# A change to a kernel

A Trainium2 kernel in raw Bass. Each change is traced through the code before it is run; then its result is given, and at the end why.

## The inputs

From the reference program:

~~~python
kernel_name = 'mk_conv_preact_d2_conv_nchw128_r4_5c31e9'
~~~

The reference program's inputs, by name, type and shape:

~~~text
x: float32 [4, 32, 64, 64]
L0_conv_conv_a_w: float32 [16, 32, 3, 3]
L0_conv_conv_a_b: float32 [16]
L0_conv_conv_b_w: float32 [16, 32, 3, 3]
L0_conv_conv_b_b: float32 [16]
L0_conv_bn_a_gamma: float32 [16]
L0_conv_bn_a_beta: float32 [16]
L0_conv_bn_a_mean: float32 [16]
L0_conv_bn_a_var: float32 [16]
L0_conv_bn_b_gamma: float32 [16]
L0_conv_bn_b_beta: float32 [16]
L0_conv_bn_b_mean: float32 [16]
L0_conv_bn_b_var: float32 [16]
L0_conv_att_a_w: float32 [1, 18, 1, 1]
L0_conv_att_a_b: float32 [1]
L0_conv_att_b_w: float32 [1, 18, 1, 1]
L0_conv_att_b_b: float32 [1]
L0_conv_att_bn_a_gamma: float32 [1]
L0_conv_att_bn_a_beta: float32 [1]
L0_conv_att_bn_a_mean: float32 [1]
L0_conv_att_bn_a_var: float32 [1]
L0_conv_att_bn_b_gamma: float32 [1]
L0_conv_att_bn_b_beta: float32 [1]
L0_conv_att_bn_b_mean: float32 [1]
L0_conv_att_bn_b_var: float32 [1]
L0_conv_attn_a_w: float32 [1, 4, 3, 3]
L0_conv_attn_b_w: float32 [1, 4, 3, 3]
L0_conv_scale1: float32 []
L0_conv_scale2: float32 []
L1_conv_offset_w: float32 [18, 32, 3, 3]
L1_conv_offset_b: float32 [18]
L1_conv_mod_w: float32 [9, 32, 3, 3]
L1_conv_mod_b: float32 [9]
L1_conv_weight: float32 [32, 32, 3, 3]
L1_conv_bias: float32 [32]
L1_conv_gamma: float32 [32]
L1_conv_beta: float32 [32]
~~~

## The kernel

This version passes the check below. Parts that the changes do not touch are left out, as marked.

~~~python
import concourse.bass as bass
from concourse import mybir
from contextlib import ExitStack
import numpy as np
B, C, H, W = 4, 32, 64, 64
NPIX = H * W
KK = 9
BR = C // 2
P128 = B * C
PAD_T = 2
XR, XC = H + 6, W + 2
AR = H + 2
CH_ROWS = 8
NCH = H // CH_ROWS
HH = H // 2
NQ = HH // CH_ROWS
NT = B * HH
NOFF = 27
NCOL = B * NOFF
ATT_ROWS = KK * B * 2
POS_ROWS = KK * 4
MAP_ROWS = ATT_ROWS + POS_ROWS
IMLEN = H * AR
NPART = 3
NXP = NPART * B
SELK = NXP * 2 + 2
KW = KK * C
G3 = 3 * C
GW = KK * G3
STEPS = 4
ZPIECE = 10
ZLEAD = 6
ZSLOTS = HH + ZLEAD
MAP_PARTS = ((0, 4, 5), (4, 6, 7), (6, 8, 8))
BR_EPS, ATT_EPS, GN_EPS, BN_EPS = 1e-3, 1e-5, 1e-5, 1e-5
BANK = 512
CREDIT = 4
V_CB, V_GAMMA, V_BETA, V_MEAN, V_VAR, V_ATTW, V_SCALE, V_DBIAS, V_DGAMMA, V_DBETA = range(10)
A_WGH, A_WGW, A_B, A_GAMMA, A_BETA, A_MEAN, A_VAR = range(7)
def conv_deform_kernel(nc, d, scratch, out):
    f32 = mybir.dt.float32
    bf16 = mybir.dt.bfloat16
    ALU = mybir.AluOpType
    ACT = mybir.ActivationFunctionType
    AX = mybir.AxisListType
    ds = bass.ds
    ctx = ExitStack()
    with ctx:
        def sb(name, shape, dt=f32):
            return ctx.enter_context(nc.sbuf_tensor(name, shape, dt))
        def sem(name):
            return ctx.enter_context(nc.semaphore(name))
# ... lines 53 to 73 left out
        dist = sb("dist", [P128, 2, KK * W])
# ... lines 75 to 77 left out
        reach_c = sb("reach_c", [P128, 2])
        reach_i = sb("reach_i", [1, NT], mybir.dt.int32)
        far_code = sb("far_code", [1, 2, 2 * NT])
        tile_code = sb("tile_code", [1, NT])
        next_far = sb("next_far", [1, NT + 1], mybir.dt.int32)
        far_r = sb("far_r", [P128, 1])
        far_w = sb("far_w", [P128, KK])
# ... lines 85 to 121 left out
        ps = ctx.enter_context(nc.psum_tensor("ps", [P128, 8 * BANK], f32))
# ... lines 123 to 157 left out
        hx_zeroed = sem("hx_zeroed")
        hx_ready = sem("hx_ready")
        off_ready = sem("off_ready")
        off_saved = sem("off_saved")
# ... lines 162 to 178 left out
        lead_saved = sem("lead_saved")
        dist_made = sem("dist_made")
        dist_ready = sem("dist_ready")
        g_ready = sem("g_ready")
# ... lines 183 to 209 left out
        def per_tile(ap):
            return ap.rearrange("p (y b k) -> p y b k", y=HH, b=B)
        dist_ps = ps[:, 0:KK * W]
        TAPS = (range(0, BANK // G3), range(BANK // G3, KK))
        def g_ps(u, h):
            at = (2 + 2 * u + h) * BANK
            return ps[:, at:at + len(TAPS[h]) * G3].rearrange("p (k r o) -> p k r o", r=3, o=C)
        tp_ps = ps[0:NPART * B * KK, 4 * BANK:5 * BANK].bitcast(bf16)
        far_ps = ps[:, 2 * BANK:2 * BANK + KW]
        def z_ps(u):
            return ps[:, (6 + u) * BANK:(6 + u) * BANK + KW]
        def pair(row):
            return xpad[:, ds(row, 2, step=HH), :]
        def col(i, n=P128):
            return small[0:n, i:i + 1]
        MV, RSTD, BS, BB, MV2, RSTD2, MVB, SQ, MEANB, DB, VARB, SC, SH, T0, T1 = \
            0, 2, 3, 4, 5, 7, 8, 10, 11, 12, 13, 14, 15, 16, 17
        ROOT_IN, ROOT_OUT, ROOT_TMP = 40, 44, 48
        PX_DMAS = 2 * KK
        NLATE = 2 * B + 5
        LOADS = [(q * CH_ROWS + (ZLEAD if q else 0), (q + 1) * CH_ROWS + ZLEAD) for q in range(NQ)]
        PIECES = [(q * ZPIECE, min((q + 1) * ZPIECE, ZSLOTS)) for q in range(NQ)]
        NORM1 = NCH // 2
        block = ctx.enter_context(nc.Block())
        FAR = H + 2
        FAR1 = 128
        def far_rows(eng, tile, turn):
            tiles, turns, code = (eng.alloc_register(n) for n in ("far_tiles", "far_turn", "far_code"))
            eng.reg_mov(tiles, 0)
            eng.reg_mov(turns, 0)
            eng.reg_load(code, next_far[0:1, 0:1])
            with eng.While(lambda: eng.snap(code, min_val=0, max_val=NT * FAR1) < NT * FAR1):
                now = eng.snap(code, min_val=0, max_val=NT * FAR1 - 1)
                t = eng.snap(now // FAR1, min_val=0, max_val=NT - 1)
                reach_t = eng.snap(now % FAR1, min_val=1, max_val=FAR)
                y, b = eng.snap(t // B, min_val=0, max_val=HH - 1), eng.snap(t % B, min_val=0, max_val=B - 1)
                tile(b, y, eng.snap(tiles, min_val=0, max_val=NT))
                eng.reg_add(tiles, tiles, 1)
                with eng.Fori(1, reach_t + 1) as e:
                    n = eng.snap(turns, min_val=0, max_val=2 * NT * FAR)
                    for i, sign in enumerate((1, -1)):
                        turn(b, y, e + 1, sign, n + i)
                    eng.reg_add(turns, turns, 2)
                eng.reg_load(code, next_far[0:1, ds(t + 1, 1)])
# ... lines 254 to 285 left out
            def store_parts(q):
                sync.wait_ge(xparts_ready, 2 * (q + 1))
                for b in range(B):
                    sync.dma_start(scratch.rearrange("(b q c) f -> b c q f", b=B, q=NPART)
                                   [b, :, :, PIECES[q][0] * P128:PIECES[q][1] * P128],
                                   xparts[b * C:(b + 1) * C, :, PIECES[q][0] * P128:PIECES[q][1] * P128])\
                        .then_inc(xparts_stored, 16)
            def load_piece(b, q):
                f0, f1 = LOADS[q][0] * P128, LOADS[q][1] * P128
                rows = scratch.rearrange("(b r) f -> b r f", b=B)[ds(b, 1), :, f0:f1]\
                    .rearrange("b r f -> (b r) f")
                sync.dma_start(xs_sb[0:NPART * C, f0:f1], rows).then_inc(xs_loaded, 16)
                sync.dma_start(xs_sb[NPART * C:P128, f0:f1], rows[0:C, :]).then_inc(xs_loaded, 16)
            def regroup_offsets(q):
                n = CH_ROWS * W
                sync.wait_ge(px_ready, 16 * (1 + q * PX_DMAS))
                sync.wait_ge(tp_saved, q + 1 + CREDIT)
                for g in range(2):
                    for k in range(KK):
                        sync.dma_start(px[g * NXP:(g + 1) * NXP, k, q * n:(q + 1) * n],
                                       tpart[k * NXP:(k + 1) * NXP,
                                             g * HH * W + q * n:g * HH * W + (q + 1) * n])\
                            .then_inc(px_ready, 16)
# ... lines 309 to 342 left out
            def stage_row(slot, row):
                for dx in range(3):
                    pool.tensor_copy(stage[:, slot, dx, :].rearrange("p (g x) -> p g x", g=2),
                                     pair(row)[:, :, dx:dx + W]).then_inc(row_staged, 1)
# ... lines 347 to 375 left out
        def _(pe):
            pe.wait_ge(norm1, 1)
            pe.wait_ge(w0_loaded, 16 * B)
            def conv_chunk(c, u):
                for t in range(KK):
                    rows = xpad[:, ds(c * CH_ROWS + (PAD_T - 1 + t // 3), CH_ROWS), t % 3:t % 3 + W]
                    mm = pe.matmul(ps[:, u * BANK:(u + 1) * BANK], w0[:, t, :], rows,
                                   start=t == 0, stop=t == KK - 1)
                mm.then_inc(conv_ready, 1)
            def att_chunk(c, u):
                pe.wait_ge(f_ready, c + (1 + CREDIT))
                pe.wait_ge(att_saved, c + (CREDIT - 1))
                pe.matmul(ps[0:B * 2, (2 + u) * BANK:(3 + u) * BANK], attw[:, :],
                          f_sb[:, ds(c * BANK, BANK)], start=True, stop=True).then_inc(att_ready, 1)
            def map_chunk(c, u):
                pe.wait_ge(sig_ready, c + (CREDIT - 1))
                rows = im2col[:, ds(c * (CH_ROWS * AR), CH_ROWS * AR)]\
                    .rearrange("p (r x) -> p r x", x=AR)[:, :, 0:W]
                pe.matmul(ps[:, (4 + u) * BANK:(5 + u) * BANK], mapw[:, :], rows,
                          start=True, stop=True).then_inc(map_ready, 1)
# ... lines 396 to 418 left out
                    map_chunk(c, c % 2)
            pe.wait_ge(late_loaded, 16 * NLATE)
            def conv_quarter(q):
                for u in range(CH_ROWS):
                    rows = q * (3 * CH_ROWS) + u * 3
                    if not (isinstance(rows, int) and rows == 0):
                        pe.wait_ge(row_staged, rows)
                    pe.wait_ge(off_saved, q * CH_ROWS + (u - 4 + CREDIT + 1))
                    for t in range(KK):
                        mm = pe.matmul(ps[:, (u % 4) * BANK:(u % 4) * BANK + NCOL],
                                       stage[:, (u + t // 3 - 1) % 4, t % 3, :],
                                       woff[:, t, :], start=t == 0, stop=t == KK - 1)
                    mm.then_inc(off_ready, 1)
            def parts_quarter(q):
                pe.wait_ge(parts_ready, q + 1)
                pe.wait_ge(tp_saved, q + CREDIT)
                for i in range(CH_ROWS):
                    mm = pe.transpose(tp_ps[:, i * P128:(i + 1) * P128],
                                      parts[:, ds(q * CH_ROWS + i, 1), :, :, :]
                                      .rearrange("p y k q b -> p (y k q b)"), identh[:, :])
                mm.then_inc(tp_ready, 1)
            pe.wait_ge(first_staged, 9)
            conv_quarter(0)
            with pe.Fori(1, NQ) as q:
                conv_quarter(q)
                parts_quarter(q - 1)
            pe.wait_ge(reach_in, NQ)
            pe.transpose(ps[:, 6 * BANK:6 * BANK + P128], reach[:, :], identf[:, :]).then_inc(reach_t, 1)
            parts_quarter(NQ - 1)
            pe.wait_ge(reach_col, 1)
            pe.matmul(ps[0:1, 7 * BANK:7 * BANK + P128], reach_c[:, 1:2], identf[:, :],
                      start=True, stop=True).then_inc(reach_row, 1)
            pe.wait_ge(reach_read, 1)
            def distance(b, y):
                w = sel[:, ds(b, 1), :].rearrange("p a n -> p (a n)")
                first = BANK // W
                for k0, k1 in ((first, KK), (0, first)):
                    mm = pe.matmul(dist_ps[:, k0 * W:k1 * W], w, px[:, k0:k1, ds(y * W, W)],
                                   start=True, stop=True)
                mm.then_inc(dist_made, 1)
            def z_row(n, u):
                for i in range(2):
                    mm = pe.matmul(z_ps(u), xs_sb[:, ds(n * P128, P128)], wzp[:, i, :],
                                   start=i == 0, stop=i == 1)
                return mm
            pe.wait_ge(wzp_ready, 4)
            pe.wait_ge(px_ready, 16 * (1 + PX_DMAS))
            distance(0, 0)
            pe.wait_ge(dist_ready, 2)
            distance(0, 1)
            with pe.Fori(0, B) as b:
                pe.wait_ge(xs_loaded, b * (32 * NQ) + 32)
                pe.wait_ge(zrow_saved, b * HH + CREDIT)
                for j in range(ZLEAD):
                    if j >= 2:
                        pe.wait_ge(lead_saved, b * ZLEAD + (j - 1))
                    z_row(j, j % 2).then_inc(lead_made, 1)
                with pe.Fori(0, NQ) as q:
                    pe.wait_ge(lead_saved, b * ZLEAD + ZLEAD)
                    pe.wait_ge(xs_loaded, b * (32 * NQ) + (q * 32 + 32))
                    pe.wait_ge(px_ready, ((q + 1) % NQ) * (16 * PX_DMAS) + 16 * (1 + PX_DMAS))
                    with pe.Fori(q * (CH_ROWS // STEPS), (q + 1) * (CH_ROWS // STEPS)) as iy:
                        y = pe.snap(iy * STEPS, min_val=0, max_val=HH - STEPS)
                        y4 = pe.snap((y + STEPS) % HH, min_val=0, max_val=HH - STEPS)
                        b4 = pe.snap(b + (y + STEPS) // HH, min_val=0, max_val=B)
                        turn = [pe.snap(b * HH + y + (i + 3), min_val=3, max_val=NT + 3)
                                for i in range(STEPS)]
                        for i in range(STEPS):
                            u = i % 2
                            pe.wait_ge(dist_ready, turn[i])
                            if i + 2 < STEPS:
                                distance(b, y + (i + 2))
                            else:
                                distance(b4, y4 + (i + 2 - STEPS))
                            pe.wait_ge(zrow_saved, turn[i])
                            z_row(y + (ZLEAD + i), u).then_inc(zrow_made, 1)
                            pe.wait_ge(hx_ready, turn[i])
                            pe.wait_ge(g_used, turn[i])
                            for h in range(2):
                                for j, k in enumerate(TAPS[h]):
                                    mm = pe.matmul(g_ps(u, h)[:, j, :, :], hx[:, u, k, :],
                                                   z_sb[:, ds(y + (i + k // 3), 3), k * C:(k + 1) * C],
                                                   start=True, stop=True)
                            mm.then_inc(g_ready, 1)
            def far_tile(b, y, n):
                pe.wait_ge(dist_ready, n + (NT + 3))
                distance(b, y)
            def far_turn(b, y, row, sign, n):
                pe.wait_ge(far_staged, n * 6 + 6)
                for ky in range(3):
                    s = slice(ky * 3 * C, (ky + 1) * 3 * C)
                    mm = pe.matmul(z_ps(0)[:, s], far_x[:, ky, :],
                                   wz[:, ds(b, 1), s], start=True, stop=True)
                mm.then_inc(far_zmade, 1)
                pe.wait_ge(far_zsaved, n + 1)
                pe.wait_ge(far_used, n + CREDIT)
                for k in range(KK):
                    mm = pe.matmul(far_ps[:, k * C:(k + 1) * C], hx[:, 0, k, :],
                                   far_z[:, k * C:(k + 1) * C], start=True, stop=True)
                mm.then_inc(far_made, 1)
            pe.wait_ge(acc_ready, NT)
            pe.wait_ge(px_ready, 16 * (1 + NQ * PX_DMAS))
            far_rows(pe, far_tile, far_turn)
            pe.wait_ge(acc_final, 1)
            pe.wait_ge(dist_ready, NT + 3)
            for c in range(NCH):
                if c >= 2:
                    pe.wait_ge(outt_saved, c - 1)
                for i in range(4):
                    mm = pe.transpose(ps[:, (c % 2) * BANK + i * P128:(c % 2) * BANK + (i + 1) * P128],
                                      acc[:, 4 * c + i, :, :].rearrange("p b o -> p (b o)"), identf[:, :])
                mm.then_inc(outt_made, 1)
            pe.wait_ge(bst_ready, 1)
            pe.matmul(ps[:, 2 * BANK:2 * BANK + 1], avg4[:, :], col(MVB), start=True, stop=True)\
                .then_inc(bmean_ready, 1)
            pe.wait_ge(bvar_in, 1)
            pe.matmul(ps[:, 3 * BANK:3 * BANK + 1], avg4[:, :], col(SQ), start=True, stop=True)\
                .then_inc(bvar_ready, 1)
        @block.scalar
        def _(act):
            act.wait_ge(warm_in, 1)
            act.activation(warm[:, 1:2], warm[:, 0:1], ACT.Sqrt).then_inc(warmed, 1)
            act.dma_start(vec[:, :], d["vec"]).then_inc(params_loaded, 16)
            act.dma_start(attm[:, :], d["attm"]).then_inc(params_loaded, 16)
            act.dma_start(attp[:, :, :], d["attp"]).then_inc(map_loaded, 16)
            act.dma_start(attt[:, :, :], d["attt"]).then_inc(map_loaded, 16)
            act.dma_start(rowm[:, :], d["rowm"]).then_inc(map_loaded, 16)
            act.dma_start(blkm[:, :, :], d["blkm"]).then_inc(map_loaded, 16)
            act.dma_start(tile_code[:, :], d["tcode"]).then_inc(map_loaded, 16)
            def root(i, n=P128, w=1):
                act.wait_ge(root_in, i + 1)
                act.activation(small[0:n, ROOT_OUT:ROOT_OUT + w], small[0:n, ROOT_IN:ROOT_IN + w],
                               ACT.Sqrt).then_inc(root_done, 1)
            root(0)
            root(1)
            root(2, MAP_ROWS, 2)
            act.activation(warm[:, 2:3], warm[:, 0:1], ACT.Sigmoid).then_inc(warmed, 1)
            act.wait_ge(bn0_ready, 1)
            def save_branches(c, u):
                act.wait_ge(conv_ready, c + 1)
                act.activation(f_sb[:, ds(c * BANK, BANK)], ps[:, u * BANK:(u + 1) * BANK],
                               ACT.Identity, bias=col(BB), scale=col(BS)).then_inc(f_ready, 1)
            def sigmoid_map(c, u):
                act.wait_ge(map_ready, c + 1)
                act.wait_ge(sig_used, c + (CREDIT - 1))
                act.activation(sig[:, u, :], ps[:, (4 + u) * BANK:(5 + u) * BANK], ACT.Sigmoid)\
                    .then_inc(sig_ready, 1)
            with act.Fori(0, NCH // 2 - 1) as ic:
                for u in range(2):
                    save_branches(ic * 2 + u, u)
            save_branches(NCH - 2, 0)
            for c in range(MAP_PARTS[0][1]):
                sigmoid_map(c, c % 2)
            save_branches(NCH - 1, 1)
            for c in range(MAP_PARTS[0][1], NCH):
                sigmoid_map(c, c % 2)
            act.activation(warm[:, 3:4], warm[:, 0:1], ACT.Sqrt).then_inc(warmed, 1)
            root(3)
            act.activation(warm[:, 4:5], warm[:, 0:1], ACT.Sigmoid).then_inc(warmed, 1)
            act.wait_ge(rbias_ready, 3)
            with act.Fori(0, NQ) as q:
                rows = ds(q * CH_ROWS, CH_ROWS)
                act.wait_ge(off_saved, q * CH_ROWS + (CH_ROWS + CREDIT))
                act.activation(mod_v[:, rows], mod_v[:, rows], ACT.Sigmoid).then_inc(mod_ready, 1)
                for r in range(3):
                    act.activation(per_tile(hy[:, r, :])[:, rows], oy_v[:, rows], ACT.Abs,
                                   bias=rbias[:, r:r + 1]).then_inc(hya_ready, 1)
                act.wait_ge(tp_ready, q + 1)
                dst = tpart[0:NPART * B * KK, :].rearrange("p (g y x) -> p g y x", g=2, x=W)
                act.activation(dst[:, :, rows, :], tp_ps.rearrange("p (y g x) -> p g y x", y=CH_ROWS, g=2),
                               ACT.Copy).then_inc(tp_saved, 1)
            def distance(u):
                act.activation(dist[:, u, :], dist_ps, ACT.Abs).then_inc(dist_ready, 1)
            def weights(u):
                for g in range(2):
                    s = slice(g * W, (g + 1) * W)
                    relu = act.activation(hx[s, u, :, s],
                                          dist[s, u, :].rearrange("p (k x) -> p k x", k=KK),
                                          ACT.Relu, bias=rbias[s, 0:1], scale=-1.0)
                relu.then_inc(hx_ready, 1)
            act.wait_ge(hx_zeroed, 1)
            act.wait_ge(dist_made, 1)
            distance(0)
            act.wait_ge(dist_ready, 2)
            weights(0)
            act.wait_ge(dist_made, 2)
            distance(1)
            with act.Fori(0, B) as b:
                act.wait_ge(xparts_stored, 16 * B * (NQ - 1))
                for j in range(ZLEAD):
                    act.wait_ge(lead_made, b * ZLEAD + (j + 1))
                    act.activation(z_sb[:, j, :], z_ps(j % 2), ACT.Copy).then_inc(lead_saved, 1)
                with act.Fori(0, NQ) as q:
                    act.wait_ge(xparts_stored, (q + (NQ - 1)) // NQ * (16 * B) + 16 * B * (NQ - 1))
                    with act.Fori(q * (CH_ROWS // STEPS), (q + 1) * (CH_ROWS // STEPS)) as iy:
                        y = act.snap(iy * STEPS, min_val=0, max_val=HH - STEPS)
                        turn = [act.snap(b * HH + y + (i + 3), min_val=3, max_val=NT + 3)
                                for i in range(STEPS)]
                        for i in range(STEPS):
                            u = i % 2
                            act.wait_ge(dist_ready, turn[i])
                            act.wait_ge(g_ready, turn[i])
                            weights(1 - u)
                            act.wait_ge(zrow_made, turn[i])
                            act.activation(z_sb[:, ds(y + (ZLEAD + i), 1), :], z_ps(u), ACT.Copy)\
                                .then_inc(zrow_saved, 1)
                            act.wait_ge(dist_made, turn[i])
                            distance(u)
            def far_tile(b, y, n):
                act.wait_ge(dist_made, n + (NT + 3))
                act.activation(dist[:, 0, :], dist_ps, ACT.Abs).then_inc(dist_ready, 1)
                act.wait_ge(dist_ready, n + (NT + 4))
                for g in range(2):
                    s = slice(g * W, (g + 1) * W)
                    relu = act.activation(hx[s, 0, :, s],
                                          dist[s, 0, :].rearrange("p (k x) -> p k x", k=KK),
                                          ACT.Relu, bias=rbias[s, 0:1], scale=-1.0)
                relu.then_inc(hx_ready, 1)
            def far_turn(b, y, row, sign, n):
                act.wait_ge(far_zmade, n + (1 + CREDIT))
                act.activation(far_z[:, :], z_ps(0), ACT.Copy).then_inc(far_zsaved, 1)
            act.wait_ge(reach_ready, 2)
            far_rows(act, far_tile, far_turn)
            act.activation(warm[:, 5:6], warm[:, 0:1], ACT.Sqrt).then_inc(warmed, 1)
            for c in range(NCH):
                act.wait_ge(outt_made, c + 1)
                dst = out_t.rearrange("p (g y x) -> p g y x", g=2, x=W)
                act.activation(dst[:, :, 4 * c:4 * c + 4, :],
                               ps[:, (c % 2) * BANK:(c % 2 + 1) * BANK]
                               .rearrange("p (y g x) -> p g y x", y=4, g=2),
                               ACT.Identity, bias=vec[:, V_DBIAS:V_DBIAS + 1]).then_inc(outt_saved, 1)
            root(4)
            act.wait_ge(bnc_ready, 1)
            for c in range(NCH):
                act.activation(out_t[:, c * BANK:(c + 1) * BANK], out_t[:, c * BANK:(c + 1) * BANK],
                               ACT.Relu, bias=col(SH), scale=col(SC)).then_inc(relu_ready, 1)
        @block.vector
        def _(vector):
            links = 0
            roots = 0
            def chain(ins):
                nonlocal links
                links += 1
                ins.then_inc(vchain, 1)
                vector.wait_ge(vchain, links)
            def rstd(dst, var, eps):
                nonlocal roots
                n, w = dst.shape
                v, r, t = (small[0:n, i:i + w] for i in (ROOT_IN, ROOT_OUT, ROOT_TMP))
                vector.tensor_scalar(v, var, eps, None, ALU.add).then_inc(root_in, 1)
                roots += 1
                vector.wait_ge(root_done, roots)
                chain(vector.reciprocal(dst, r))
                chain(vector.tensor_tensor(t, dst, dst, ALU.mult))
                chain(vector.scalar_tensor_tensor(t, t, -0.5, v, ALU.mult, ALU.mult))
                chain(vector.scalar_tensor_tensor(dst, t, 1.5, dst, ALU.add, ALU.mult))
            vector.memset(warm[:, :], 1.0).then_inc(warm_in, 1)
            for s_ in (far_zmade, far_used, f_ready, att_saved, sig_ready, sig_used, off_ready, off_saved, tp_saved,
                       zrow_saved, g_used):
                vector.sem_inc(s_, CREDIT)
            for s_, n in ((dist_ready, 1), (hx_ready, 2), (zrow_made, 2), (g_ready, 3)):
                vector.sem_inc(s_, n)
            for r in range(3):
                vector.memset(rbias[:, r:r + 1], 1.0 - r).then_inc(rbias_ready, 1)
            for c in range(NCH):
                if c % 2 == 0:
                    vector.wait_ge(x_loaded[c // 2], 16)
                vector.bn_stats(stats[:, c, :], x_sb[:, c * BANK:(c + 1) * BANK]).then_inc(st_ready, 1)
            vector.wait_ge(st_ready, NCH)
            chain(vector.bn_aggr(small[:, MV:MV + 2], stats[:, :, :]))
            rstd(col(RSTD), col(MV + 1), GN_EPS)
            vector.wait_ge(xpad_zeroed, 1)
            inner = xpad[:, PAD_T:PAD_T + H, 1:1 + W]
            x3 = x_sb[:, :].rearrange("p (y x) -> p y x", y=H)
            ends = [0] + [min((2 * i + 3) * CH_ROWS + 1, H) for i in range(NORM1)]
            for r0, r1 in zip(ends[:-1], ends[1:]):
                vector.tensor_scalar(inner[:, r0:r1, :], x3[:, r0:r1, :], col(MV), col(RSTD),
                                     ALU.subtract, ALU.mult).then_inc(norm1, 1)
            vector.wait_ge(params_loaded, 32)
            p_ = lambda i: vec[:, i:i + 1]
            rstd(col(BS), p_(V_VAR), BR_EPS)
            chain(vector.tensor_tensor(col(BS), col(BS), p_(V_GAMMA), ALU.mult))
            chain(vector.tensor_tensor(col(BB), p_(V_CB), p_(V_MEAN), ALU.subtract))
            vector.scalar_tensor_tensor(col(BB), col(BB), col(BS), p_(V_BETA), ALU.mult, ALU.add)\
                .then_inc(bn0_ready, 1)
            vector.tensor_scalar(attw[:, :], attm[:, :], p_(V_ATTW), None, ALU.mult)\
                .then_inc(attw_ready, 1)
            vector.wait_ge(map_loaded, 80)
            R = MAP_ROWS
            a_ = lambda i: attp[:, i, :]
            t0, t1 = small[0:R, T0:T0 + 2], small[0:R, T1:T1 + 2]
            s_att, u_ = small[0:R, 21:23], small[0:R, 23:25]
            M_ATT, M_GH, M_GW, M_PR, M_ONE = (rowm[:, i:i + 1] for i in range(5))
            rstd(s_att, a_(A_VAR), ATT_EPS)
            chain(vector.tensor_tensor(s_att, s_att, a_(A_GAMMA), ALU.mult))
            chain(vector.tensor_tensor(t0, a_(A_B), a_(A_MEAN), ALU.subtract))
            chain(vector.tensor_scalar(u_, t0, M_ONE, M_ATT, ALU.mult, ALU.add))
            chain(vector.scalar_tensor_tensor(u_, a_(A_WGH), M_GH, u_, ALU.mult, ALU.add))
            chain(vector.scalar_tensor_tensor(u_, a_(A_WGW), M_GW, u_, ALU.mult, ALU.add))
            chain(vector.tensor_tensor(u_, u_, s_att, ALU.mult))
            chain(vector.scalar_tensor_tensor(u_, a_(A_BETA), M_ONE, u_, ALU.mult, ALU.add))
            chain(vector.tensor_tensor(u_, u_, attt[:, 0, :], ALU.mult))
            chain(vector.tensor_scalar(t1, attt[:, 1, :], M_GH, None, ALU.mult))
            chain(vector.scalar_tensor_tensor(t1, attt[:, 1, :], M_GW, t1, ALU.mult, ALU.add))
            chain(vector.scalar_tensor_tensor(t1, attt[:, 1, :], M_PR, t1, ALU.mult, ALU.add))
            chain(vector.tensor_tensor(u_, u_, t1, ALU.add))
            chain(vector.tensor_scalar(mapw[:, :], blkm[:, 0, :], small[0:R, 23:24], None, ALU.mult))
            vector.scalar_tensor_tensor(mapw[:, :], blkm[:, 1, :], small[0:R, 24:25], mapw[:, :],
                                        ALU.mult, ALU.add).then_inc(mapw_ready, 1)
            vector.wait_ge(wz_loaded, 16 * 4)
            wzq = [wz_parts[:, i, :] for i in range(3)]
            chain(vector.tensor_copy(wzq[0], wz_rep))
            chain(vector.tensor_tensor(wz_rest, wz_rep, wzq[0], ALU.subtract))
            chain(vector.tensor_copy(wzq[1], wz_rest))
            chain(vector.tensor_tensor(wzq[2], wz_rest, wzq[1], ALU.subtract))
            chain(vector.memset(wzp[:, 1, :], 0.0))
            for i, group, part in ((0, slice(0, 3 * C), 0), (0, slice(3 * C, 4 * C), 1),
                                   (1, slice(0, C), 2), (1, slice(C, 2 * C), 1)):
                vector.tensor_copy(wzp[group, i, :], wz_parts[group, part, :]).then_inc(wzp_ready, 1)
            vector.wait_ge(attpad_zeroed, 1)
            att3 = attpad.rearrange("p (r x) -> p r x", x=AR)
            def save_att(c, u):
                vector.wait_ge(att_ready, c + 1)
                vector.tensor_copy(att3[:, ds(c * CH_ROWS + 1, CH_ROWS), 1:1 + W],
                                   ps[0:B * 2, (2 + u) * BANK:(3 + u) * BANK]
                                   .rearrange("p (r x) -> p r x", x=W)).then_inc(att_saved, 1)
            def add_branches(c):
                xs = [x_sb[:, (c + u) * BANK:(c + u + 1) * BANK] for u in range(2)]
                for u in range(2):
                    vector.wait_ge(sig_ready, c + u + 1 + CREDIT)
                    vector.scalar_tensor_tensor(prod[:, u, 0:BANK], sig[:, u, :], p_(V_SCALE),
                                                f_sb[:, (c + u) * BANK:(c + u + 1) * BANK],
                                                ALU.mult, ALU.mult).then_inc(sig_used, 1)
                for u in range(2):
                    vector.wait_ge(sig_used, c + u + 1 + CREDIT)
                    vector.tensor_tensor(xs[u], prod[:, u, 0:BANK], xs[u], ALU.add).then_inc(x1_ready, 1)
                for u in range(2):
                    vector.wait_ge(x1_ready, c + u + 1)
                    vector.bn_stats(stats[:, c + u, :], xs[u]).then_inc(st_ready, 1)
            with vector.Fori(0, NCH // 2 - 1) as ic:
                for u in range(2):
                    save_att(ic * 2 + u, u)
            add_branches(0)
            save_att(NCH - 2, 0)
            add_branches(2)
            save_att(NCH - 1, 1)
            for c in range(MAP_PARTS[0][1], NCH, 2):
                add_branches(c)
            vector.wait_ge(st_ready, 2 * NCH)
            chain(vector.bn_aggr(small[:, MV2:MV2 + 2], stats[:, :, :]))
            rstd(col(RSTD2), col(MV2 + 1), GN_EPS)
            pieces2 = ((0, CH_ROWS), (HH - 1, HH + CH_ROWS), (CH_ROWS, HH - 1), (HH + CH_ROWS, H))
            for i, (r0, r1) in enumerate(pieces2):
                vector.tensor_scalar(inner[:, r0:r1, :], x3[:, r0:r1, :], col(MV2),
                                     col(RSTD2), ALU.subtract, ALU.mult).then_inc(norm2, 1)
                if i == 1:
                    vector.wait_ge(norm2, 2)
                    for slot, row in ((3, PAD_T - 1), (0, PAD_T), (1, PAD_T + 1)):
                        for dx in range(3):
                            vector.tensor_copy(stage[:, slot, dx, :].rearrange("p (g x) -> p g x", g=2),
                                               pair(row)[:, :, dx:dx + W]).then_inc(first_staged, 1)
            vector.wait_ge(late_loaded, 16 * NLATE)
            links_q = 6
            def link(ins, q, n):
                ins.then_inc(quarter_link, 1)
                vector.wait_ge(quarter_link, q * links_q + (n + 1))
            def split_rows(q, step):
                n = PIECES[q][1] - PIECES[q][0] if isinstance(q, int) else ZPIECE
                src = [xpad[:, ds(q * ZPIECE + g * HH, n), 1:1 + W] for g in range(2)]
                rest = xrest[:, 0:n * P128].rearrange("p (n g x) -> p g n x", g=2, x=W)
                dst = [xparts[:, i, ds(q * (ZPIECE * P128), n * P128)]
                       .rearrange("p (n g x) -> p g n x", g=2, x=W) for i in range(NPART)]
                if step > 0:
                    vector.wait_ge(split, q * 6 + 2 * step)
                for g in range(2):
                    if step == 0:
                        vector.tensor_copy(dst[0][:, g], src[g]).then_inc(split, 1)
                    elif step == 1:
                        vector.tensor_tensor(rest[:, g], src[g], dst[0][:, g], ALU.subtract).then_inc(split, 1)
                    elif step == 2:
                        vector.tensor_copy(dst[1][:, g], rest[:, g]).then_inc(split, 1)
                    else:
                        vector.tensor_tensor(dst[2][:, g], rest[:, g], dst[1][:, g],
                                             ALU.subtract).then_inc(xparts_ready, 1)
            def offsets(q):
                y = q * CH_ROWS
                for u in range(CH_ROWS):
                    vector.wait_ge(off_ready, y + (u + 1 + CREDIT))
                    vector.tensor_tensor(offs[:, ds(y + u, 1), :],
                                         ps[:, (u % 4) * BANK:(u % 4) * BANK + NCOL],
                                         offb[:, :], ALU.add).then_inc(off_saved, 1)
                    if u % 2 == 0:
                        split_rows(q, u // 2)
                vector.wait_ge(off_saved, y + (CH_ROWS + CREDIT))
                rows = ds(y, CH_ROWS)
                vector.tensor_reduce(reach[:, :].rearrange("p (y b) -> p y b", b=B)[:, rows],
                                     oy_v[:, rows], AX.X, ALU.max,
                                     apply_absolute_value=True).then_inc(reach_in, 1)
                rest = hyt[:, 0:CH_ROWS * B * KK].rearrange("p (y b k) -> p y b k", y=CH_ROWS, b=B)
                part = [parts[:, rows, :, i, :].rearrange("p y k b -> p y b k") for i in range(NPART)]
                link(vector.tensor_copy(part[0], ox_v[:, rows]), q, 0)
                link(vector.tensor_tensor(rest, ox_v[:, rows], part[0], ALU.subtract), q, 1)
                link(vector.tensor_copy(part[1], rest), q, 2)
                vector.tensor_tensor(part[2], rest, part[1], ALU.subtract).then_inc(parts_ready, 1)
            def vertical_weights(q):
                rows = ds(q * CH_ROWS, CH_ROWS)
                vector.wait_ge(mod_ready, q + 1)
                for r in range(3):
                    hyr = per_tile(hy[:, r, :])[:, rows]
                    vector.wait_ge(hya_ready, q * 3 + (r + 1))
                    link(vector.tensor_scalar(hyr, hyr, -1.0, 0.0, ALU.add, ALU.min), q, 3 + r)
                    vector.scalar_tensor_tensor(hyr, hyr, -2.0, mod_v[:, rows], ALU.mult, ALU.mult)\
                        .then_inc(hy_ready, 1)
# ... lines 832 to 844 left out
            vector.wait_ge(reach_read, 1)
            chain(vector.tensor_copy(far_code[:, 1, 0:NT], reach_i[:, :]))
            chain(vector.memset(far_code[:, 0, :], float(FAR1 * NT)))
            chain(vector.tensor_tensor(tile_code[:, :], tile_code[:, :], far_code[:, 1, 0:NT], ALU.add))
            chain(vector.scalar_tensor_tensor(far_code[:, 0, 0:NT], far_code[:, 1, 0:NT], 1.0,
                                              tile_code[:, :], ALU.min, ALU.mult))
            chain(vector.tensor_scalar(far_code[:, 0, 0:NT], far_code[:, 0, 0:NT], float(FAR1 * NT),
                                       None, ALU.add))
            chain(vector.memset(far_code[:, 1, NT:2 * NT], float(FAR1 * NT)))
            for i in range(7):
                a_, b_ = far_code[:, i % 2, :], far_code[:, 1 - i % 2, :]
                chain(vector.tensor_tensor(b_[:, 0:NT], a_[:, 0:NT], a_[:, 1 << i:NT + (1 << i)], ALU.min))
            vector.tensor_copy(next_far[:, :], far_code[:, 1, 0:NT + 1]).then_inc(reach_ready, 2)
            vector.wait_ge(hy_ready, NQ * 3)
            with vector.Fori(0, B) as b:
# ... lines 860 to 875 left out
            def far_tile(b, y, n):
                vector.memset(far_r[:, :], 1.0).then_inc(far_turns, 1)
# ... lines 878 to 906 left out
            vector.wait_ge(reach_ready, 2)
            vector.wait_ge(acc_ready, NT)
            far_rows(vector, far_tile, far_turn)
            vector.drain().then_inc(acc_final, 1)
# ... lines 911 to 935 left out
def _lay_out(i):
# ... lines 937 to 940 left out
    def bf(v):
        return (np.ascontiguousarray(v, f).view(np.uint32) >> 16).astype(np.uint16)
# ... lines 943 to 951 left out
    d["vec"] = np.tile(np.stack(cols, 1), (B, 1))
    ow, ob = L1("offset_w"), L1("offset_b")
    d["woff"] = taps(np.concatenate([ow[0::2], ow[1::2], L1("mod_w")])).transpose(1, 2, 0)
    d["offb"] = np.tile(np.concatenate([ob[0::2], ob[1::2], L1("mod_b")]), (P128, B))
# ... lines 956 to 959 left out
    d["attp"] = np.tile(np.array(per, f).T[None], (MAP_ROWS, 1, 1))
    tap = np.concatenate([np.repeat(np.arange(KK), B * 2), np.repeat(np.arange(KK), 4)])
    chan = np.concatenate([np.zeros(ATT_ROWS, int), np.tile([1, 2, 3, 0], KK)])
    attn = np.stack([taps(L0("attn_a_w"))[0], taps(L0("attn_b_w"))[0]])
    d["attt"] = np.stack([attn[:, 0, tap], attn[:, chan, tap]]).transpose(2, 0, 1)
    kind = np.concatenate([np.zeros(ATT_ROWS, int), np.tile([1, 2, 3, 4], KK)])
# ... lines 966 to 968 left out
    rb = np.concatenate([np.tile(np.repeat(np.arange(B), 2), KK), np.full(POS_ROWS, -1)])
    rbr = np.concatenate([np.tile([0, 1], KK * B), np.full(POS_ROWS, -1)])
# ... lines 971 to 985 left out
    d["avg4"] = ((p[:, None] % C) == (p[None] % C)).astype(f) / f(B)
    d["tcode"] = (128 * (np.arange(NT, dtype=f) - NT))[None]
    d["identf"] = np.eye(P128, dtype=f)
    d["identh"] = bf(np.eye(P128))
# ... lines 990 to 1002 left out
def kernel(**inputs):
# ... lines 1004 to 1008 left out
    for name, v in data.items():
        arrays[f"in_{name}"] = v
        aps[name] = nc.dram_tensor(f"in_{name}", v.shape, mybir.dt.from_np(v.dtype),
                                   kind="ExternalInput").ap()
    out = nc.dram_tensor("out", (P128, NPIX), mybir.dt.float32, kind="ExternalOutput").ap()
    scratch = nc.dram_tensor("scratch", (B * NPART * C, ZSLOTS * P128), mybir.dt.bfloat16).ap()
# ... lines 1015 to 1018 left out
~~~

## The check

Each version is built for the chip and then run in the instruction-level simulator with its race detector on. The run must end, and the outputs must be finite and agree with the reference within bounds. A version can fail by a data race, a semaphore race, a deadlock, NaN or inf, wrong values, a read of memory that it has not written, or a refusal by the build. The simulator fills memory that was never written with NaN and refuses most reads of bytes that still belong to an earlier tile. The race detector takes semaphore waits and drains, with what follows from them, as order. Queue order serves between TensorE's matmuls and transposes, except in the row-tile case below; on another engine it does not order a compute instruction's write after an earlier compute instruction's read, whatever the distance. It also counts as data races, when nothing orders them, two engines on one PSUM bank and 32-partition quadrant, reads included; two matmuls from different row tiles of one tiling mode into one bank and quadrant; and two Pool instructions in which different Q7 cores both read or both write the same 16 partitions, the cores being counted from each operand's start partition. A wait on an engine's compute instruction covers its earlier compute instructions. Most reads of SBUF or PSUM bytes last written under another tensor's name are refused, padding included.

## Change 1, to the kernel above

~~~diff
--- before.py
+++ after.py
@@ -616,16 +616,18 @@
                                 for i in range(STEPS)]
                         for i in range(STEPS):
                             u = i % 2
+                            act.wait_ge(hx_ready, turn[i])
+                            act.wait_ge(dist_made, turn[i])
+                            distance(u)
                             act.wait_ge(dist_ready, turn[i])
                             act.wait_ge(g_ready, turn[i])
                             weights(1 - u)
                             act.wait_ge(zrow_made, turn[i])
                             act.activation(z_sb[:, ds(y + (ZLEAD + i), 1), :], z_ps(u), ACT.Copy)\
                                 .then_inc(zrow_saved, 1)
-                            act.wait_ge(dist_made, turn[i])
-                            distance(u)
             def far_tile(b, y, n):
                 act.wait_ge(dist_made, n + (NT + 3))
+                act.wait_ge(hx_ready, n + (NT + 3))
                 act.activation(dist[:, 0, :], dist_ps, ACT.Abs).then_inc(dist_ready, 1)
                 act.wait_ge(dist_ready, n + (NT + 4))
                 for g in range(2):
~~~

### Trace

1. Diff, in order.
 - Main ACT loop: the `wait_ge(dist_made, turn[i])` and `distance(u)` pair moves from the end of a trip to its start. It reads PSUM banks 0-1 (576 columns), writes `dist[:, u]` and increments `dist_ready`.
 - A new `act.wait_ge(hx_ready, turn[i])` stands before it.
 - `far_tile` on ACT gains `act.wait_ge(hx_ready, n + (NT + 3))` before the Abs that writes `dist[:, 0]`.

2. Starting counts. Vector adds 1 to `dist_ready`, 2 to `hx_ready`, 2 to `zrow_made`, 3 to `g_ready`, and CREDIT=4 to `zrow_saved` and `g_used`. ACT's prelude runs distance(0), weights(0), distance(1), leaving `dist_ready`=3 and `hx_ready`=3. PE's prelude leaves `dist_made`=2.

3. Could the earlier wait form a cycle?
 - T=3: `hx_ready` 3 is met by weights(0). PE passes `dist_ready` 3, runs distance(0,2), and `dist_made` becomes 3. ACT runs distance(0), giving `dist_ready` 4. `g_ready` 3 is already there. weights(1) gives `hx_ready` 4. PE's z_row gives `zrow_made` 3, and the copy gives `zrow_saved` 5.
 - T=4: PE needs `dist_ready` 4, now produced earlier than before. ACT needs `g_ready` 4, from PE's trip 3, which needed `hx_ready` 3.
 - Last, T=130: `hx_ready` 130 comes from trip 129, and `dist_made` reaches 130. Each wait looks to an earlier trip or to an earlier point of the same one, so there is no cycle.

4. Does distance(u) overwrite `dist[:, u]` while an earlier weights reads it? At T=3 the reader of slot 0 is the prelude weights(0), ended by `hx_ready` 3. At T=4, slot 1 was read by trip 3's weights(1), ended by `hx_ready` 4. The increment sits on the second Relu; the first precedes it on ACT, and the check's rule covers it. The new wait orders this write after the read.

5. Can weights(1-u) read its slot too soon, its `dist_ready` wait being met by a different increment now that distance(u) comes first? Slot 1-u was written by the distance that raised `dist_ready` to T. PE's distance in trip T waits for `dist_ready` T before it makes `dist_made` T, and ACT waits for that before distance(u). Value T is therefore reached before the next increment is issued, so neither a stale read nor an ambiguous wait arises. `hx_ready` T needs all of ACT's weights so far plus vector's 2, since nothing printed besides these raises it before the far rows.

6. PSUM banks 0-1: PE rewrites them in trip T+1 after `dist_ready` T+1, the increment of the Abs that read them. Banks 2-5 hold g and banks 6-7 hold z, so the moved read meets no other bank's writer.

7. `dist_ready` T+1 formerly also covered trip T's weights and z copy. Did anything lean on that?
 - PE reading `hx[:, u]`: its own `hx_ready` T, from trip T-1.
 - PE writing `z_ps(u)`: `zrow_saved` T comes from trip T-2's copy of the same bank (trip 3 gives 5).
 - PE reading `z_sb` through row y+i+4: that row was saved in trip T-2 or is a lead row; `zrow_saved` T or `lead_saved` covers it.
 - ACT writing `hx[:, 1-u]`: `g_ready` T, which ends PE's trip T-1.
 - Next batch: `zrow_saved` b*32+4 is 36 for b=1, exactly 4+32, so lead writes follow every copy.

8. Transition to the far rows. The main loop ends with `dist_ready`=131, `hx_ready`=131 and `dist_made`=130.
 - `far_tile` n=0 waits `dist_made` 131 and `hx_ready` 131. The last weights(0) reads `dist[:, 0]` and now runs after the last distance(1), so `dist_ready` 131 no longer covers it; the added wait does. Each far tile raises `hx_ready` by 1, so n+131 is reached.
 - PE's far_turn writes bank 6 through `z_ps(0)`. `dist_ready` 131 no longer covers trip 130's copy, but that trip has u=1 and reads bank 7. Bank 6 was last copied in trip 129, before the distance that makes 131. The order holds.
 - Far matmuls read `hx[:, 0]` after `far_zsaved`, an ACT increment later than the Relus.

9. The output transposes write banks 0-1 after `dist_ready` 131, whose Abs is the last main-loop read of those banks. With far tiles, `far_zsaved` follows each far Abs. Lines 860-875 and 878-906 of the vector block are left out, so any wait there cannot be read. Operands are unchanged, and the values computed stay the same.

10. Weighing: no fault was met. The riskiest access is the early write of `dist[:, u]`, closed by `act.wait_ge(hx_ready, turn[i])`; next is far bank 6, closed by trip parity and `dist_ready` 131. The forecast is a pass.

Verdict before the run: it passes the check (chance of passing: 93 in 100).

### Result

The version passed the check.

## Why change 1 passed

A near version failed with a data race:

~~~text
RaceCondition: Single-core race (core 0)
WRITE(dist) without proper synchronization with prior op READ(dist) which is Activation instruction #589, but this WRITE is only synchronized with Activation instructions through #588.
Prior Instruction I-2224 : ACT Activation wait:S[g_ready]>=R[Activation_tmp_2217] out=[dt.float32@hx_set:[[2304, 64], [128, 9], [1, 64]]] in=[dt.float32@dist_set:[[1152, 64], [1, 576]], dt.float32@rbias_set:[[3, 64], [1, 1]], -1, 0] func=ActivationFunctionType.Relu 
[cut]
~~~

From that version to this one:

~~~diff
--- before.py
+++ after.py
@@ -628,4 +628,5 @@
             def far_tile(b, y, n):
                 act.wait_ge(dist_made, n + (NT + 3))
+                act.wait_ge(hx_ready, n + (NT + 3))
                 act.activation(dist[:, 0, :], dist_ps, ACT.Abs).then_inc(dist_ready, 1)
                 act.wait_ge(dist_ready, n + (NT + 4))
~~~

The easiest place to break was the hand-over from the main loop to the far rows. With `distance(u)` moved first, the last trip (turn 130, u=1) runs distance(1), raising `dist_ready` to 131, and only then weights(0), which reads `dist[:, 0]`. PE's far distance waits for `dist_ready` 131, so `dist_made` 131 covers ACT only through that distance, not through those Relus. The first far Abs writes `dist[:, 0]`. The added `act.wait_ge(hx_ready, n + (NT + 3))` asks for 131, the count that the last weights(0) completes (3 + 128).

The near version lacks exactly that line. Its message names a Relu that waits on `g_ready` and reads `dist`, #589, with the write synchronized only through #588. Only the main loop's weights have that `g_ready` wait, so #589 is likely the first Relu of the final weights(0), #588 the final distance(1), and the writer the far Abs; the cut message does not print the write.

Inside the loop, `act.wait_ge(hx_ready, turn[i])` does the same work for each slot. The deciding rule comes from the check: queue order on ACT does not order a compute instruction's write after an earlier compute instruction's read, while a wait on an engine's compute instruction covers its earlier compute instructions.

On a chip. No chip run of this version is shown, and a pass in the simulator leaves that open.

The trace in hindsight. The forecast was right. Step 8 decided it: it said that "`dist_ready` 131 no longer covers it; the added wait does", which is the gap that the near version's message shows. Step 4 closed the same hazard inside the loop with real counts. The recount agrees: after 128 trips `dist_ready` is 131, `hx_ready` 131 and `dist_made` 130, and bank 6 was last copied at turn 129. Step 9 noted that the vector lines are left out; the pass settles, for the check, that nothing there leaned on the old order. Step 3's deadlock doubt is settled likewise.

To carry over. When an operation that raises a semaphore is moved ahead of other work on its engine, recheck every later wait on that count, including those after the loop, for reads it used to cover. Here the far tile's write needed its own wait on the count raised by the last reader.
